# A change to a kernel

A Trainium2 kernel in raw Bass. Each change is traced through the code before it is run; then its result is given, and at the end why.

## The inputs

From the reference program:

~~~python
kernel_name = 'mk_decoder_preln_d2_seqx_r8_6da7cf'
~~~

The reference program's inputs, by name, type and shape:

~~~text
x: float32 [16, 128, 128]
ctx_1024: float32 [16, 128, 128]
L0_attn_mask: bool [256, 256]
L0_attn_Wq: float32 [128, 128]
L0_attn_Wk: float32 [128, 128]
L0_attn_Wv: float32 [128, 128]
L0_attn_Wout: float32 [128, 128]
L0_xattn_w_out: float32 [128, 128]
L0_xattn_b_out: float32 [128]
L0_ffn_W_exp: float32 [128, 512]
L0_ffn_b_exp: float32 [512]
L0_ffn_up_weights: float32 [9, 256, 2, 2]
L0_ffn_up_bias: float32 [512]
L0_ffn_down_weights: float32 [9, 256, 2, 2]
L0_ffn_W_con: float32 [512, 128]
L0_ffn_b_con: float32 [128]
L0_ffn_down_bias: float32 [128]
L1_attn_W_Q: float32 [512, 128]
L1_attn_W_K: float32 [512, 128]
L1_attn_W_V: float32 [512, 128]
L1_attn_W_g_w: float32 [512, 128]
L1_attn_W_g_b: float32 [512]
L1_attn_W_O: float32 [128, 512]
L1_attn_decay_log: float32 [8]
L1_xattn_Wq: float32 [128, 128]
L1_xattn_bq: float32 [128]
L1_xattn_Wk: float32 [128, 128]
L1_xattn_bk: float32 [128]
L1_xattn_Wv: float32 [128, 128]
L1_xattn_bv: float32 [128]
L1_xattn_Wo: float32 [128, 128]
L1_xattn_bo: float32 [128]
L1_ffn_Wr: float32 [128, 8]
L1_ffn_br: float32 [8]
L1_ffn_W1: float32 [8, 128, 512]
L1_ffn_b1: float32 [8, 512]
L1_ffn_W2: float32 [8, 512, 128]
L1_ffn_b2: float32 [8, 128]
~~~

## The kernel

This version passes the check below. Parts that the changes do not touch are left out, as marked.

~~~python
import numpy as np
from contextlib import ExitStack
import concourse.bass as bass
from concourse import mybir
FP32 = mybir.dt.float32
BF16 = mybir.dt.bfloat16
I32 = mybir.dt.int32
U32 = mybir.dt.uint32
ALU = mybir.AluOpType
ACT = mybir.ActivationFunctionType
AX = mybir.AxisListType
B = 16
T = 128
D = 128
EPS = 1e-5
G, J = 4, 4
DH = D // (G * J)
EARLY, LATE = slice(0, 12), slice(12, B)
class Core:
    def __init__(self, nc, ctx):
# ... lines 21 to 23 left out
        self.mean = self.sb("mean", [T, B, 1])
        self.rstd = self.sb("rstd", [T, B, 1])
        self.dev = self.sb("dev", [T, B])
        self.var = self.sb("var", [T, B])
# ... lines 28 to 31 left out
        self.ones = self.sb("ones", [128, 128])
# ... lines 33 to 35 left out
        self.bank = [ctx.enter_context(nc.psum_tensor(f"bank{i}", [128, 512], FP32)) for i in range(8)]
        self.layer_sems = []
    def sb(self, name, shape, dt=FP32):
        return self.ctx.enter_context(self.nc.sbuf_tensor(name, shape, dt))
# ... lines 40 to 42 left out
    def sems(self, layer, names):
        return [self.sem(f"{layer}_{n}") for n in names.split()]
# ... lines 45 to 48 left out
        self.sync, self.gpsimd, self.scalar, self.vector, self.tensor = sync, gpsimd, scalar, vector, tensor
def over(ap, n):
    p, m = ap.shape
# ... lines 52 to 64 stand in the diff
        .then_inc(s_var, 1)
def inverse_deviation(core, pool, seqs, s_var, s_rstd, n=0):
    pool.wait_ge(s_var, 6 * (n + 1))
    pool.tensor_tensor(core.var[:, seqs], core.var[:, seqs], core.eps[:, seqs], ALU.add).then_inc(s_rstd, 1)
    pool.wait_ge(s_rstd, 2 * n + 1)
    pool.tensor_tensor(core.rstd[:, seqs, 0], core.var[:, seqs], core.neg_half[:, seqs], ALU.pow)\
        .then_inc(s_rstd, 1)
def normalise(core, dve, dst, b):
    return dve.tensor_scalar(dst, core.x[:, b, :], core.mean[:, b, :], core.rstd[:, b, :],
                             ALU.subtract, ALU.mult)
class AttnMem:
    def __init__(self, core, part):
        def sb(name, shape, dt=FP32):
            return part.enter_context(core.nc.sbuf_tensor(name, shape, dt))
# ... lines 79 to 94 left out
        self.wq, self.wk, self.wv = (sb(f"at_{w}", [D, D]) for w in ("wq", "wk", "wv"))
        self.ctx = sb("at_ctx", [T, B, D])
        self.bias = sb("at_bias", [T, D])
Q = 4
K_SLOTS = 3
GROUPS = B // Q
V = 2 * B
LO, HI = 5, 4
def spin(core, pe, bank, n):
    for _ in range(n):
        pe.matmul(bank[:, 0:128], core.ident_b[:, :], core.ident_b[:, :], start=True, stop=True)
# ... lines 106 to 133 left out
def attention(core, m, f, lin, a, sems, then):
# ... lines 135 to 139 left out
     col_made, biased, up_done, gelu_done, down_done, ff_done, ff_stat) = sems.at
# ... lines 141 to 145 left out
    scale = float(DH) ** -0.5
# ... lines 147 to 164 left out
    def var_at(i):
        g, late = divmod(i - 6, Q)
# ... lines 167 to 169 left out
    def rows(g):
# ... lines 171 to 185 left out
        for dst, src in ((lin.gap, "c_gap"), (lin.tri, "c_tri"), (lin.gate_bias, "gate_bias_col")):
# ... lines 187 to 202 left out
        for dst, src in ((lin.wq, "lin_WqT"), (lin.wk, "lin_WkT"), (lin.wv, "lin_WvT"), (lin.wg, "lin_WgT")):
# ... lines 204 to 225 left out
    def gpsimd(pool):
        def inverse(vg):
            seqs = slice(Q * (vg % GROUPS), Q * (vg % GROUPS) + Q)
# ... lines 229 to 243 left out
        def residual(g):
            seqs = slice(Q * (g % GROUPS), Q * (g % GROUPS) + Q)
# ... lines 246 to 249 left out
        def values(g):
            seqs = slice(Q * (g - GROUPS), Q * (g - GROUPS) + Q)
# ... lines 252 to 255 left out
        def fold(step):
# ... lines 257 to 268 left out
            else:
                pool.wait_ge(folded, step)
                dst, one, two = fold_views(row, f.part, forward=not down)
                pool.tensor_tensor(dst, one, two, ALU.add).then_inc(folded, 1)
        def fold_bias(stage):
# ... lines 274 to 282 left out
            dst, one, two = fold_views(row, part, forward=True)
# ... lines 284 to 300 left out
        step = 0
# ... lines 302 to 340 left out
    def scalar(act):
        def normalise(s):
            g, b = s // Q, s % B
            if s % Q == 0:
                act.wait_ge(rstd, 3 * (g + 1))
                if g >= 2:
                    act.wait_ge(x_res, g - 1)
            act.activation(m.n[:, g % 2, s % Q, :], core.x[:, b, :], ACT.Identity,
                           bias=m.shift[:, b:b + 1], scale=core.rstd[:, b, :]).then_inc(normed, 1)
        def copy_round(r):
# ... lines 351 to 363 left out
            else:
                if kind == "k" and g >= 2:
                    act.wait_ge(k_made, Q * (g - 1))
                dst = m.kT if kind == "k" else m.q
# ... lines 368 to 375 left out
        def copy_mix(i):
            cols = slice(0 if i - 1 < V else 2, 3 if i >= 2 else 2)
# ... lines 378 to 429 left out
    def vector(dve):
        def vary(vg):
            seqs = slice(Q * (vg % GROUPS), Q * (vg % GROUPS) + Q)
            st, dev, var = core.stats[:, seqs, :], core.dev[:, seqs], core.var[:, seqs]
            mean = core.mean[:, seqs, 0]
# ... lines 435 to 459 left out
        def finish(s):
            b = s % B
            dve.wait_ge(mixed, s + 2)
            if s % Q == 0:
                dve.wait_ge(x_res, s // Q + 1)
            dve.tensor_tensor(core.x[:, b, :], bank_o[:, 2 * T:3 * T], core.x[:, b, :], ALU.add)\
                .then_inc(x_done, 1)
# ... lines 467 to 495 left out
        ones = m.v[:, :, :, :, :].rearrange("p s b h w -> p (s b h w)")\
# ... lines 497 to 743 left out
class FoldMem:
    def __init__(self, core, part):
        sb = core.sb
        def sb_part(name, shape):
            return part.enter_context(core.nc.sbuf_tensor(name, shape, FP32))
# ... lines 749 to 753 left out
        self.out_bias = sb("fo_out_bias", [T, 2, D])
# ... lines 755 to 775 left out
        sb = core.sb
        self.wq, self.wk, self.wv, self.wg = (sb(f"li_{w}", [D, C4 * 128]) for w in ("wq", "wk", "wv", "wg"))
        self.wo = sb("li_wo", [128, C4, D])
# ... lines 779 to 784 left out
NH5 = 16
D5 = D // NH5
TOP = 4
REAL, CORR, CROSS, EVEN, ODD, BACK, TURNED = range(7)
BH = B * NH5
HALVES = BH // 128
class AutoMem:
    def __init__(self, core):
        sb = core.sb
        self.dft = sb("au_dft", [T, 7, T])
        self.wq, self.wk, self.wv, self.wo = (sb(f"au_{w}", [D, D]) for w in ("wq", "wk", "wv", "wo"))
        self.bias = [sb(f"au_bias_{w}", [T, Q, D]) for w in ("q", "k", "v")]
        self.out_bias = sb("au_out_bias", [T, D])
# ... lines 798 to 804 left out
    def load(self, sp, a):
        sp.dma_start(self.dft[:, :, :], a["c_dft"].rearrange("p (k t) -> p k t", k=7)).then_inc(self.loaded, 16)
        for dst, src in ((self.wq, "auto_WqT"), (self.wk, "auto_WkT"), (self.wv, "auto_WvT"), (self.wo, "auto_WoT"),
                         (self.iota, "c_iota")):
            sp.dma_start(dst[:, :], a[src]).then_inc(self.loaded, 16)
        sp.dma_start(self.out_bias[:, :], a["L1_xattn_bo"].partition_broadcast(T)).then_inc(self.loaded, 16)
# ... lines 811 to 813 left out
        for dst, src in zip(self.bias, ("L1_xattn_bq", "L1_xattn_bk", "L1_xattn_bv")):
            for i in range(Q):
                sp.dma_start(dst[0:1, i, :], a[src].unsqueeze(0)).then_inc(self.loaded, 16)
    def make_constants(self, pool):
        for t in self.bias:
            pool.memset(t[:, :, :], 0.0).then_inc(self.zeroed, 1)
    def scale_biases(self, pool):
        pool.wait_ge(self.loaded, 16 * (7 + 3 * Q))
        for t in self.bias:
            pool.tensor_scalar(t[0:1, :, :], t[0:1, :, :], float(T), None, ALU.mult).then_inc(self.scaled, 1)
        pool.wait_ge(self.scaled, 3)
def linear_and_correlation(core, m, au, ro, a, ctx, then):
    nc = core.nc
    (s_var, s_rstd, stat, au_early, au_early_rstd, normed, turned, n_copied, k_proj, q_proj, gate_proj, v_proj,
     clipped, raised, tanhed, v_copied, zeroed, phi_done, a_done, decayed, num_done, den_done, den_copied,
     inv_done, weighed, gated, out_done, x_done) = core.sems(
        "li",
        "var rstd stat au_var au_rstd normed turned n_copied k_proj q_proj gate_proj v_proj clipped "
# ... lines 832 to 845 stand in the diff
    bank_den = bank_a[0][:, 0:2 * T]
    ro_var, ro_rstd = then.s_var, then.s_rstd
    half = H4 // 2
# ... lines 849 to 851 left out
    dft, wq, wk, wv, wo, iota, cx = au.dft, au.wq, au.wk, au.wv, au.wo, au.iota, au.ctx
    bias, out_bias, ctx_loaded = au.bias, au.out_bias, au.ctx_loaded
    bank_zz, bank_c = (core.bank[0], core.bank[6]), (core.bank[0], core.bank[6])
    bank_kk, bank_qq = (core.bank[3], core.bank[7]), (core.bank[2], core.bank[1])
    bank_vv = (core.bank[5], core.bank[4])
    def four(ap):
        return ap.rearrange("p (i d) -> p i d", i=Q)
    def sb(name, shape, dt=FP32):
        return ctx.enter_context(nc.sbuf_tensor(name, shape, dt))
    y_even, oT = sb("au_y", [T, B, D]), sb("au_oT", [D, 2, 2 * T])
# ... lines 862 to 875 left out
    q_sp, k_sp5 = sb("au_q_sp", [T, 2, Q, D]), sb("au_k_sp5", [T, 2, Q, D])
    q_turned = sb("au_q_turned", [T, 2, Q, D])
    prod = sb("au_prod", [T, 2, 2, Q, D])
    v_sp = sb("au_v_sp", [T, B, D])
    spec = sb("au_spec", [T, 2, B, NH5])
    corr = sb("au_corr", [128, HALVES, T])
    top_v = sb("au_top_v", [128, HALVES, 8])
    top_i = sb("au_top_i", [128, HALVES, 8], U32)
    lag = sb("au_lag", [128, HALVES, 8])
# ... lines 885 to 898 stand in the diff
        for g in range(2, groups):
            sp.wait_ge(transformed, Q * (g - 1))
            au.load_ctx(sp, a, g)
    def dve_first(dve):
        dve.wait_ge(s_rstd, 2)
        normalise(core, dve, n[:, :], 0).then_inc(normed, 1)
    def vector(dve):
        def prepare(b):
            dve.wait_ge(turned, b)
            normalise(core, dve, n[:, :], b).then_inc(normed, 1)
# ... lines 909 to 931 left out
        def finish(b):
            dve.wait_ge(out_done, b + 1)
            dve.tensor_tensor(core.x[:, b, :], bank_z[:, 0:D], core.x[:, b, :], ALU.add).then_inc(x_done, 1)
            dve.wait_ge(x_done, b + 1)
            dve.bn_stats(core.stats[:, b, :], core.x[:, b, :]).then_inc(stat, 1)
        def step(b, first=False, left=2):
# ... lines 938 to 942 left out
            if not first:
                finish(b - 1)
# ... lines 945 to 952 left out
        dve.wait_ge(s_rstd, 2 * groups)
        step(0, first=True)
        for b in range(1, B - 2):
            step(b)
# ... lines 957 to 1012 stand in the diff
        dve.wait_ge(w_sum, 1)
        dve.reciprocal(w_inv[:, :], w_tot[:, :]).then_inc(w_sum, 1)
        dve.wait_ge(w_sum, 2)
        dve.tensor_tensor(w[:, :, :], w[:, :, :], w_inv[:, :].unsqueeze(2).to_broadcast([128, HALVES, TOP]),
                          ALU.mult).then_inc(w_sum, 1)
        dve.wait_ge(w_sum, 3)
        dve.wait_ge(coded, 2)
        for i in range(HALVES):
            for k in range(TOP):
                dve.tensor_scalar(pick[:, i, k, :], iota[:, :], lag[:, i, k:k + 1], w[:, i, k:k + 1],
                                  ALU.is_equal, ALU.mult).then_inc(kernels, 1)
        count = HALVES * TOP
        for step in (2, 1):
            dve.wait_ge(kernels, count)
            dve.tensor_tensor(pick[:, :, 0:step, :], pick[:, :, 0:step, :], pick[:, :, step:2 * step, :],
                              ALU.add).then_inc(kernels, 1)
# ... lines 1029 to 1050 stand in the diff
        def gate(b):
            pool.wait_ge(weighed, b + 1)
            pool.wait_ge(inv_done, b + 1)
            halves = yT[:, :, :].rearrange("p (r k) t -> p r k t", r=2)
            pool.tensor_tensor(halves, halves, inv[:, :, :].unsqueeze(2).to_broadcast([128, 2, 2, T]), ALU.mult)\
                .then_inc(gated, 1)
        for b in range(B - 2):
            gate(b)
            if b == 1:
                au.scale_biases(pool)
        inverse_deviation(core, pool, EARLY, au_early, au_early_rstd)
# ... lines 1062 to 1089 stand in the diff
    def scalar(act):
        def turn(b):
            act_turn(act, b, bank_v)
        def features(b):
            for i, (proj, bank, clip, ex) in enumerate(((k_proj, bank_k, clip_k, exp_k),
                                                        (q_proj, bank_q, clip_q, exp_q))):
                act.wait_ge(proj, b + 1)
                act.activation(clip[:, :, :], by_chunk(bank[:, :]), ACT.Relu, scale=-1.0)\
                    .then_inc(clipped, 1)
                act.wait_ge(clipped, 2 * b + i + 1)
                act.activation(ex[:, :, :], clip[:, :, :], ACT.Exp, scale=-1.0).then_inc(raised, 1)
        def denominators(b, first=False):
# ... lines 1102 to 1106 left out
            act.activation(den[:, :, :], bank_den.rearrange("p (r t) -> p r t", r=2), ACT.Identity,
                           bias=den_eps[:, :], scale=2.0).then_inc(den_copied, 1)
        def values(b):
            act.wait_ge(v_proj, b + 1)
            act.activation(v[:, :, :], bank_v[:, :].rearrange("p (h w) -> p h w", h=H4), ACT.Copy)\
                .then_inc(v_copied, 1)
        def gates(b, first=False):
# ... lines 1114 to 1116 left out
            for c in range(C4):
                ins = act.activation(tanh[:, c, :], bank_g[:, c * T:(c + 1) * T], ACT.Tanh,
                                     bias=m.gate_bias[:, c:c + 1], scale=0.5)
# ... lines 1120 to 1134 left out
        def copy_transforms(b):
            act.wait_ge(transformed, b + 1)
            if b >= 2:
                act.wait_ge(projected, b - 1)
            act.activation(z[:, b % 2, :], bank_zz[b % 2][:, 0:2 * T], ACT.Copy).then_inc(z_copied, 1)
        def copy_values(g):
            act.wait_ge(projected, Q * (g + 1))
            act.activation(v_sp[:, Q * g:Q * g + Q, :], four(bank_vv[g % 2][:, :]), ACT.Copy).then_inc(v_copied5, 1)
# ... lines 1143 to 1149 stand in the diff
        for b in range(B):
            copy_transforms(b)
            if b == 0:
# ... lines 1153 to 1157 left out
        exchange(groups - 1)
        copy_values(groups - 1)
        for i in range(HALVES):
            act.wait_ge(corr_done, i + 1)
            act.activation(corr[:, i, :], bank_c[i][:, 0:T], ACT.Copy, scale=1.0 / D5)\
                .then_inc(corr_copied, 1)
        act.wait_ge(coded, 1)
# ... lines 1165 to 1174 stand in the diff
                act.wait_ge(wo_done, 2 * (i - 1))
# ... lines 1176 to 1181 stand in the diff
        mm.then_inc(proj, 1)
    def pe_turn(pe):
        pe.wait_ge(normed, 1)
        pe.transpose(bank_k[:, 0:T], n[:, :], core.ident[:, :]).then_inc(turned, 1)
    def pe_keys(pe):
        pe.wait_ge(m.loaded, 80)
        pe.wait_ge(n_copied, 1)
        pe_project(pe, m.wk, bank_k, k_proj)
    def pe_queries(pe):
        pe_project(pe, m.wq, bank_q, q_proj)
# ... lines 1192 to 1194 left out
    def tensor(pe):
        def turn(b):
            pe.wait_ge(v_copied, b)
            pe.wait_ge(normed, b + 1)
            pe.transpose(bank_v[:, 0:T], n[:, :], core.ident[:, :]).then_inc(turned, 1)
        def project_kq(b):
            pe.wait_ge(n_copied, b + 1)
# ... lines 1202 to 1208 left out
        def attend(b, first=False):
# ... lines 1210 to 1212 left out
            for c in range(C4):
                for r in range(2):
                    rows = slice(64 * r, 64 * r + 64)
# ... lines 1216 to 1236 left out
        def out(b, first=False):
            pe.wait_ge(gated, b + 1)
            if not first:
                pe.wait_ge(x_done, b)
            for c in range(C4):
                mm = pe.matmul(bank_z[:, 0:D], yT[:, c, :], m.wo[:, c, :],
                               start=(c == 0), stop=(c == C4 - 1))
            mm.then_inc(out_done, 1)
        def step(b, first=False, second=False, left=2):
# ... lines 1246 to 1258 left out
        step(0, first=True)
        step(1, second=True)
# ... lines 1261 to 1263 left out
        def transform(b):
            g, i = b // Q, b % Q
            if b >= 2:
                pe.wait_ge(z_copied, b - 1)
            pe.wait_ge(ctx_loaded[g % 2], 16 * (g // 2 + 1))
            pe.matmul(bank_zz[b % 2][:, T:2 * T], cx[:, g % 2, i, :], dft[:, REAL, :], start=True, stop=True)
# ... lines 1270 to 1284 stand in the diff
                pe.wait_ge(v_copied5, g - 1)
            pe.matmul(bank_vv[g % 2][:, i * D:(i + 1) * D], z[:, b % 2, T:2 * T], wv[:, :], start=True, stop=True)\
                .then_inc(projected, 1)
        attend(B - 1)
        transform(0)
        out(B - 2)
# ... lines 1291 to 1309 stand in the diff
            pe.wait_ge(summed, groups // HALVES * (i + 1))
            for k in range(2):
                mm = pe.matmul(bank_c[i][:, 0:T],
                               spec[:, k, seqs * i:seqs * (i + 1), :].rearrange("p b h -> p (b h)"),
                               dft[:, CORR + k, :], start=(k == 0), stop=(k == 1))
# ... lines 1315 to 1321 stand in the diff
        spin(core, pe, core.bank[7], 14)
        pe.wait_ge(kernels, HALVES * TOP + 2)
        for i in range(HALVES):
            mm = pe.transpose(core.bank[4][:, i * 128:(i + 1) * 128], pick[:, i, 0, :], core.ident[:, :])
        mm.then_inc(k_turned, 1)
        spin(core, pe, core.bank[7], 6)
        pe.wait_ge(k_copied, 1)
        for r in range(2):
            pe.matmul(core.bank[5 + r][:, 0:BH], dft[:, EVEN + r, :], kern_t[:, :], start=True, stop=True)\
# ... lines 1331 to 1338 stand in the diff
                for k, y5 in enumerate((y_even, y_odd)):
                    mm = pe.matmul(core.bank[p % 2][:, i * T:(i + 1) * T], y5[:, 2 * p + i, :], dft[:, BACK + k, :],
                                   start=(k == 0), stop=(k == 1))
            mm.then_inc(o_done, 1)
        def wo_out(p):
# ... lines 1344 to 1356 stand in the diff
                inverse(p + 1)
            wo_out(p)
        then.pe_turn(pe, 0)
    programs = Programs(sync, gpsimd, scalar, vector, tensor)
    programs.s_var, programs.s_rstd = s_var, s_rstd
    programs.dve_first, programs.act_turn = dve_first, act_turn
    programs.pe_turn, programs.pe_keys, programs.pe_queries = pe_turn, pe_keys, pe_queries
    programs.pe_values_and_gate = pe_values_and_gate
    return programs
# ... lines 1366 to 1370 left out
PAIRS = E6 // 2
TILES = 5
SHARED = 2
ROW = D + E6
# ... lines 1375 to 1385 left out
class RouteMem:
    def __init__(self, core):
        sb = core.sb
# ... lines 1389 to 1392 left out
        self.earlier = sb("ro_earlier", [128, 128])
# ... lines 1394 to 1400 left out
        self.loaded, = core.sems("rc", "loaded")
    def load(self, sp, a):
        for dst, src in ((self.wr, a["L1_ffn_Wr"]), (self.br, a["L1_ffn_br"].partition_broadcast(T)),
# ... lines 1404 to 1407 left out
            sp.dma_start(dst[:, :], src).then_inc(self.loaded, 16)
# ... lines 1409 to 1413 left out
def experts(core, m, a, out, ctx, sems):
    nc = core.nc
    groups = B // Q
    table = nc.dram_tensor("mo_table", (B * T + B, ROW), FP32, kind="Internal").ap()
    planes = nc.dram_tensor("mo_planes", (PLANE_ROWS, D), FP32, kind="Internal").ap()
    by_token = planes[0:T * KINDS * B, :].rearrange("(t k b) d -> t k b d", k=KINDS, b=B)
# ... lines 1420 to 1428 stand in the diff
    x_in = core.sems("mo", " ".join(f"x_in{e}" for e in range(E6)))
    fetched = sems.resumed[30:34]
# ... lines 1431 to 1433 left out
    def places(e):
        if e % 2 == 0:
            return ((0, slice(0, 128), slice(0, 128)), (1, slice(0, 128), slice(128, 256)),
                    (SHARED, slice(0, REST), slice(256, CAP)))
        return ((SHARED, slice(64, 64 + REST), slice(0, REST)), (3, slice(0, 128), slice(64, 192)),
                (4, slice(0, 128), slice(192, 320)))
    def columns(e):
        return slice(0, CAP) if e % 2 == 0 else slice(320, 640)
# ... lines 1442 to 1445 left out
    def sb(name, shape, dt=FP32):
        return ctx.enter_context(nc.sbuf_tensor(name, shape, dt))
# ... lines 1448 to 1473 left out
    rows = sb("mo_rows", [128, PAIRS, TILES, ROW])
# ... lines 1475 to 1486 left out
    def fetch(eng, g):
        seqs = slice(Q * g, Q * g + Q)
# ... lines 1489 to 1553 left out
    def scalar(act):
# ... lines 1555 to 1567 left out
        def bias(e):
# ... lines 1569 to 1571 left out
            for r, (tile, at, _) in enumerate(places(e)):
                ins = act.activation(gb2[at, e % 2, r, :], b2[at, e, :], ACT.Copy,
                                     scale=rows[at, e // 2, tile, D + e:D + e + 1])
            ins.then_inc(biased.sem, 1)
        copy_x(0)
        bias(0)
        for e in range(E6):
            for c in range(CH6):
                act.wait_ge(*up_done(CH6 * e + c + 1))
                act.activation(h[:, c, 0:width(e)], bank_up[c % 2][:, 0:width(e)], ACT.Silu,
                               bias=b1[:, e, c:c + 1]).then_inc(silu_done.sem, 1)
            if e + 1 < E6:
                copy_x(e + 1)
                bias(e + 1)
        act.wait_ge(*warmed(1))
        act.wait_ge(stored, 16 * PAIRS * TILES)
        for g in range(1, groups, 2):
            fetch(act, g)
        for g in range(1, groups, 2):
# ... lines 1591 to 1597 stand in the diff
            mm = pe.transpose(bank_n[g % 2][:, i * T:(i + 1) * T], n[:, Q * g + i, 0:D], core.ident[:, :])
        mm.then_inc(turned, 1)
    def tensor(pe):
        def logit(g):
            pe.wait_ge(n_copied, g + 1)
            for b in range(Q * g, Q * g + Q):
                mm = pe.matmul(bank_l[:, b * E6:(b + 1) * E6], nT[:, g % 2, b % Q * T:(b % Q + 1) * T],
                               wr[:, :], start=True, stop=True)
# ... lines 1606 to 1619 stand in the diff
                pe.wait_ge(*reached_done(len(PIECES) * i + k + 1))
                for b in range(seqs.start, seqs.stop):
# ... lines 1622 to 1625 left out
            spin(core, pe, core.bank[7], 12)
# ... lines 1627 to 1635 left out
        pe.matmul(bank_c[:, 1:2], earlier_b[:, :], ranks[:, 1, T - 1:T], start=False, stop=True)\
            .then_inc(summed, 1)
        pe.wait_ge(slotted, 5)
        pe.transpose(bank_n[0][:, 0:128], slots[:, :], core.ident[:, :]).then_inc(slots_turned, 1)
# ... lines 1640 to 1682 left out
        pe.wait_ge(coded, 6)
        for e in range(3):
            mapping(e)
            spin(core, pe, core.bank[7], 16 if e < 2 else 10)
        turn_x(0)
        spin(core, pe, core.bank[7], 6)
# ... lines 1689 to 1699 left out
                turn_x(e + 1)
            down(e, 3)
# ... lines 1702 to 1708 stand in the diff
            nonlocal steps
            steps += 1
# ... lines 1711 to 1713 left out
        for dst, src in ((lanes_b, lanes), (same_b, same), (earlier_b, earlier), (spare_b, spare)):
            dve.tensor_copy(dst[:, :], src[:, :]).then_inc(cast.sem, 1)
        dve.wait_ge(*logits(groups))
        dve.wait_ge(step, done(dve.tensor_tensor(
            p[:, :, :], bank_l[:, 0:B * E6].rearrange("t (b e) -> t b e", b=B), over(br[:, :], B), ALU.add)))
        dve.wait_ge(step, done(dve.tensor_reduce(red[:, :], p[:, :, :], AX.X, ALU.max)))
        dve.tensor_tensor(p[:, :, :], p[:, :, :], per_token(red[:, :]), ALU.subtract).then_inc(centred.sem, 1)
        dve.wait_ge(*centred(1))
        dve.wait_ge(step, done(dve.scalar_tensor_tensor(
            out=tmp[:, :, :], in0=p[:, :, :], scalar=0.0, in1=per_expert(iota[:, :]),
            op0=ALU.is_equal, op1=ALU.mult)))
        dve.wait_ge(step, done(dve.tensor_reduce(red[:, :], tmp[:, :, :], AX.X, ALU.min)))
        dve.wait_ge(step, done(dve.tensor_tensor(pick[0][:, :, :], per_expert(iota[:, :]),
                                                 per_token(red[:, :]), ALU.is_equal)))
        dve.wait_ge(step, done(dve.scalar_tensor_tensor(
            out=flat(tmp), in0=flat(pick[0]), scalar=-FAR, in1=flat(p), op0=ALU.mult, op1=ALU.add)))
        dve.wait_ge(step, done(dve.tensor_reduce(red[:, :], tmp[:, :, :], AX.X, ALU.max)))
        second = done(dve.tensor_tensor(tmp[:, :, :], tmp[:, :, :], per_token(red[:, :]), ALU.is_equal))
# ... lines 1732 to 1807 left out
        def mark(e):
            if e >= 2:
                dve.wait_ge(*mapped(e - 1))
            for k in range(2):
                seqs = slice(B // 2 * k, B // 2 * k + B // 2)
# ... lines 1813 to 1829 left out
        def gate(e):
# ... lines 1831 to 1833 left out
            for r, (tile, at, _) in enumerate(places(e)):
                dve.scalar_tensor_tensor(out=y[at, e // 2, tile, :], in0=y_bank(tile)[at, 0:D],
                                         scalar=rows[at, e // 2, tile, D + e:D + e + 1],
                                         in1=gb2[at, e % 2, r, :], op0=ALU.mult, op1=ALU.add)\
# ... lines 1838 to 1847 left out
        for g in range(groups):
            seqs = slice(Q * g, Q * g + Q)
            dve.wait_ge(*fetched[g](16))
            dve.tensor_tensor(core.x[:, seqs, :], core.x[:, seqs, :], got[:, 0, seqs, :], ALU.add)\
                .then_inc(x_part.sem, 1)
            dve.wait_ge(*x_part(g + 1))
            dve.tensor_tensor(core.x[:, seqs, :], core.x[:, seqs, :], got[:, 1, seqs, :], ALU.add)\
                .then_inc(x_done.sem, 1)
# ... lines 1856 to 1861 stand in the diff
        core = Core(nc, ctx)
        lin = LinMem(core)
# ... lines 1864 to 1867 left out
        sems = AttnSems(core)
        with ExitStack() as part:
            part.enter_context(nc.sbuf_tensor("last_y", [T, B * D + 4 * T], FP32))
            third = experts(core, ro, a, out, part, sems)
        with ExitStack() as part:
            second = linear_and_correlation(core, lin, au, ro, a, part, third)
        first = attention(core, m, f, lin, a, sems, second)
# ... lines 1875 to 1900 left out
def _constants():
# ... lines 1902 to 1914 left out
    turned = weight * np.where(second[:, None], -cos, sin)
    turned[64] = 0
# ... lines 1917 to 2004 left out
~~~

## The check

Each version is built for the chip and then run in the instruction-level simulator with its race detector on. The run must end, and the outputs must be finite and agree with the reference within bounds. A version can fail by a data race, a semaphore race, a deadlock, NaN or inf, wrong values, a read of memory that it has not written, or a refusal by the build. The simulator fills memory that was never written with NaN and refuses most reads of bytes that still belong to an earlier tile. The race detector takes semaphore waits and drains, with what follows from them, as order. Queue order serves between TensorE's matmuls and transposes, except in the row-tile case below; on another engine it does not order a compute instruction's write after an earlier compute instruction's read, whatever the distance. It also counts as data races, when nothing orders them, two engines on one PSUM bank and 32-partition quadrant, reads included; two matmuls from different row tiles of one tiling mode into one bank and quadrant; and two Pool instructions in which different Q7 cores both read or both write the same 16 partitions, the cores being counted from each operand's start partition. A wait on an engine's compute instruction covers its earlier compute instructions. Most reads of SBUF or PSUM bytes last written under another tensor's name are refused, padding included.

## Change 1, to the kernel above

~~~diff
--- before.py
+++ after.py
@@ -52,13 +52,13 @@
     return ap.unsqueeze(1).to_broadcast([p, n, m])
 def four_seqs(g):
     return slice(Q * g, Q * g + Q)
-def variance(core, dve, seqs, s_var, n=0):
+def variance(core, dve, seqs, s_var, n=0, half=0.5):
     st, mean, dev, var = core.stats[:, seqs, :], core.mean[:, seqs, 0], core.dev[:, seqs], core.var[:, seqs]
     dve.tensor_tensor(mean, st[:, :, 1], st[:, :, 4], ALU.add).then_inc(s_var, 1)
     dve.tensor_tensor(dev, st[:, :, 1], st[:, :, 4], ALU.subtract).then_inc(s_var, 1)
     dve.tensor_tensor(var, st[:, :, 2], st[:, :, 5], ALU.add).then_inc(s_var, 1)
     dve.wait_ge(s_var, 6 * n + 3)
-    dve.tensor_scalar(mean, mean, 0.5, None, ALU.mult).then_inc(s_var, 1)
+    dve.tensor_scalar(mean, mean, half, None, ALU.mult).then_inc(s_var, 1)
     dve.scalar_tensor_tensor(out=dev, in0=dev, scalar=0.25, in1=dev, op0=ALU.mult, op1=ALU.mult).then_inc(s_var, 1)
     dve.wait_ge(s_var, 6 * n + 5)
     dve.scalar_tensor_tensor(out=var, in0=var, scalar=1.0 / D, in1=dev, op0=ALU.mult, op1=ALU.add)\
@@ -832,14 +832,14 @@
         "raised tanhed v_copied zeroed phi_done a_done decayed num_done den_done den_copied "
         "inv_done weighed gated out_done x_done")
     (au_var, au_rstd, au_stat, au_normed, transformed, z_copied, projected, k_biased, q_biased, exchanged, crossed,
-     paired, v_copied5, v_biased, summed, corr_done, corr_copied, top, idx, coded, w_sum, w_exp,
-     kernels, k_turned, k_copied, k_spec, k_spec_copied, biased, y_even_done, y_odd_done, o_done,
-     o_copied, wo_done, au_x_done) = core.sems(
+     v_copied5, v_biased, summed, corr_done, corr_copied, ranked, coded, w_sum, w_exp,
+     kernels, k_turned, k_copied, k_spec, k_spec_copied, biased, y_even_done, y_odd_done, y_late_done, o_done,
+     o_copied, wo_done, au_x_done, moved) = core.sems(
         "au",
         "var rstd stat normed transformed z_copied projected k_biased q_biased exchanged crossed "
-        "paired v_copied v_biased summed corr_done corr_copied top idx coded w_sum w_exp kernels "
-        "k_turned k_copied k_spec k_spec_copied biased y_even_done y_odd_done o_done o_copied "
-        "wo_done x_done")
+        "v_copied v_biased summed corr_done corr_copied ranked coded w_sum w_exp kernels "
+        "k_turned k_copied k_spec k_spec_copied biased y_even_done y_odd_done y_late_done o_done "
+        "o_copied wo_done x_done moved")
     groups = B // Q
     bank_q, bank_k, bank_g, bank_v = core.bank[0], core.bank[6], core.bank[2], core.bank[3]
     bank_a, bank_num, bank_z = core.bank[4:6], core.bank[1], core.bank[7]
@@ -885,14 +885,17 @@
     w, w_tot, w_inv = sb("au_w", [128, HALVES, TOP]), sb("au_w_tot", [128, HALVES]), sb("au_w_inv", [128, HALVES])
     pick = sb("au_pick", [128, HALVES, TOP, T])
     kern_t = sb("au_kern_t", [T, BH])
-    k_sp = sb("au_k_sp", [T, 2, B, NH5])
+    k_sp = sb("au_k_sp", [T, B // 2, NH5])
     y_odd = sb("au_y_odd", [T, B, D])
-    def by_head(eng, dst, r, g, done):
+    def by_head(eng, dst, spectrum, g, done):
         seqs = slice(Q * g, Q * g + Q)
-        k = k_sp[:, r, seqs, :].rearrange("p b h -> p (b h)").unsqueeze(2).to_broadcast([T, Q * NH5, D5])
+        k = spectrum.unsqueeze(2).to_broadcast([T, Q * NH5, D5])
         eng.tensor_tensor(dst[:, seqs, :].rearrange("p i (h d) -> p (i h) d", d=D5),
                           v_sp[:, seqs, :].rearrange("p i (h d) -> p (i h) d", d=D5), k, ALU.mult)\
             .then_inc(done, 1)
+    def in_bank(r, g):
+        return core.bank[5 + r][:, Q * g * NH5:Q * (g + 1) * NH5]
+    wo_bank = (core.bank[2], core.bank[3], core.bank[7], core.bank[2])
     def sync(sp):
         au.load(sp, a)
         ro.load(sp, a)
@@ -957,56 +960,69 @@
         dve.wait_ge(stat, EARLY.stop)
         variance(core, dve, EARLY, au_early)
         step(B - 2, left=1)
-        def au_prepare(g, par):
-            for i in range(Q):
+        def au_prepare(g, par, which=slice(0, Q)):
+            for i in range(Q)[which]:
                 normalise(core, dve, n_au[:, par, i, :], Q * g + i).then_inc(au_normed, 1)
         def add_biases(g, par):
             dve.wait_ge(projected, Q * (g + 1))
             if g >= 2:
-                dve.wait_ge(paired, g - 1)
                 dve.wait_ge(exchanged, 2 * (g - 1))
             dve.tensor_tensor(q_sp[:, par, :, :], four(bank_qq[par][:, :]), bias[0][:, :, :], ALU.add)\
                 .then_inc(q_biased, 1)
             dve.tensor_tensor(k_sp5[:, par, :, :], four(bank_kk[par][:, :]), bias[1][:, :, :], ALU.add)\
                 .then_inc(k_biased, 1)
         def cross(g, par):
+            dve.wait_ge(q_biased, g + 1)
             dve.wait_ge(k_biased, g + 1)
+            dve.tensor_tensor(prod[:, par, 0, :, :], q_sp[:, par, :, :], k_sp5[:, par, :, :], ALU.mult)\
+                .then_inc(crossed, 1)
             dve.wait_ge(exchanged, 2 * (g + 1))
             dve.tensor_tensor(prod[:, par, 1, :, :], q_turned[:, par, :, :], k_sp5[:, par, :, :], ALU.mult)\
                 .then_inc(crossed, 1)
         def head_sums(g, par):
-            dve.wait_ge(crossed, g + 1)
-            dve.wait_ge(paired, g + 1)
+            dve.wait_ge(crossed, 2 * (g + 1))
             dve.tensor_reduce(spec[:, :, Q * g:Q * g + Q, :].rearrange("p k i h -> p k (i h)"),
                               prod[:, par, :, :, :].rearrange("p k i (h d) -> p k (i h) d", d=D5), AX.X, ALU.add)\
                 .then_inc(summed, 1)
+        def add_value_bias(k):
+            dve.wait_ge(v_copied5, 2 * (k + 1))
+            rows = v_sp[0:1, 2 * Q * k:2 * Q * (k + 1), :].rearrange("p (u i) d -> p u (i d)", u=2)
+            dve.tensor_tensor(rows, rows, bias[2][0:1, :, :].rearrange("p i d -> p (i d)").unsqueeze(1)
+                              .to_broadcast([1, 2, Q * D]), ALU.add).then_inc(v_biased, 1)
         dve.wait_ge(au_early_rstd, 2)
-        au_prepare(0, 0)
+        au_prepare(0, 0, slice(0, 1))
         decay(B - 1)
+        au_prepare(0, 0, slice(1, Q))
         finish(B - 2)
+        au_prepare(1, 1)
         weigh(B - 1)
         invert(B - 1)
-        finish(B - 1)
-        dve.wait_ge(stat, B)
-        variance(core, dve, LATE, au_var)
-        au_prepare(1, 1)
-        dve.wait_ge(au_rstd, 2)
         for g in range(groups):
-            add_biases(g, g % 2)
-            if g + 2 < groups:
-                dve.wait_ge(transformed, Q * (g + 1))
-                au_prepare(g + 2, g % 2)
-            cross(g, g % 2)
-            head_sums(g, g % 2)
+            par = g % 2
+            if g == 1:
+                dve.wait_ge(au_rstd, 2)
+                dve.wait_ge(transformed, 2 * Q)
+                au_prepare(3, 1)
+            add_biases(g, par)
+            if g == 0:
+                finish(B - 1)
+                dve.wait_ge(stat, B)
+                variance(core, dve, LATE, au_var)
+                dve.wait_ge(transformed, Q)
+                au_prepare(2, 0)
+            cross(g, par)
+            head_sums(g, par)
         for i in range(HALVES):
             dve.wait_ge(corr_copied, i + 1)
-            dve.max(top_v[:, i, :], corr[:, i, :]).then_inc(top, 1)
-        dve.wait_ge(top, HALVES)
+            dve.max(top_v[:, i, :], corr[:, i, :]).then_inc(ranked, 1)
+            if i == 0:
+                add_value_bias(0)
+        dve.wait_ge(ranked, HALVES)
         for i in range(HALVES):
-            dve.max_index(top_i[:, i, :], top_v[:, i, :], corr[:, i, :]).then_inc(idx, 1)
+            dve.max_index(top_i[:, i, :], top_v[:, i, :], corr[:, i, :]).then_inc(ranked, 1)
         dve.tensor_tensor(w[:, :, :], top_v[:, :, 0:TOP], top_v[:, :, 0:1].to_broadcast([128, HALVES, TOP]),
                           ALU.subtract).then_inc(coded, 1)
-        dve.wait_ge(idx, HALVES)
+        dve.wait_ge(ranked, 2 * HALVES)
         dve.tensor_copy(lag[:, :, :], top_i[:, :, :]).then_inc(coded, 1)
         dve.wait_ge(w_exp, 1)
         dve.tensor_reduce(w_tot[:, :], w[:, :, :], AX.X, ALU.add).then_inc(w_sum, 1)
@@ -1029,22 +1045,28 @@
             count += 1
         def au_finish(g):
             dve.wait_ge(wo_done, Q * (g + 1))
-            dve.tensor_tensor(core.x[:, Q * g:Q * g + Q, :], four(core.bank[2 + g % 2][:, :]),
+            dve.tensor_tensor(core.x[:, Q * g:Q * g + Q, :], four(wo_bank[g][:, :]),
                               core.x[:, Q * g:Q * g + Q, :], ALU.add).then_inc(au_x_done, 1)
             dve.wait_ge(au_x_done, g + 1)
             for b in range(Q * g, Q * g + Q):
                 dve.bn_stats(core.stats[:, b, :], core.x[:, b, :]).then_inc(au_stat, 1)
+        add_value_bias(1)
+        dve.wait_ge(v_biased, 2)
+        dve.wait_ge(k_spec, 1)
+        by_head(dve, y_even, in_bank(0, 0), 0, y_even_done)
+        dve.wait_ge(k_spec, 2)
         dve.wait_ge(k_spec_copied, 1)
-        dve.wait_ge(v_biased, groups)
+        by_head(dve, y_odd, in_bank(1, 0), 0, y_odd_done)
+        by_head(dve, y_even, in_bank(0, 1), 1, y_even_done)
+        by_head(dve, y_odd, in_bank(1, 1), 1, y_odd_done)
+        for g in (2, 3):
+            by_head(dve, y_even, in_bank(0, g), g, y_even_done)
         for g in range(groups):
-            by_head(dve, y_even, 0, g, y_even_done)
-        dve.wait_ge(biased, B)
-        for g in range(groups):
+            if g == groups - 1:
+                dve.wait_ge(biased, Q)
             au_finish(g)
             dve.wait_ge(au_stat, Q * (g + 1))
-            variance(core, dve, four_seqs(g), ro_var, g)
-            if g >= 1:
-                then.dve_prepare(dve, g - 1)
+            variance(core, dve, four_seqs(g), ro_var, g, half=-0.5)
         then.dve_prepare(dve, groups - 1)
     def gpsimd(pool):
         au.make_constants(pool)
@@ -1062,28 +1084,22 @@
         gate(B - 2)
         gate(B - 1)
         inverse_deviation(core, pool, LATE, au_var, au_rstd)
-        for g in range(groups):
-            par = g % 2
-            pool.wait_ge(k_biased, g + 1)
-            if g >= 2:
-                pool.wait_ge(summed, g - 1)
-            pool.tensor_tensor(prod[:, par, 0, :, :], q_sp[:, par, :, :], k_sp5[:, par, :, :], ALU.mult)\
-                .then_inc(paired, 1)
-            pool.wait_ge(v_copied5, g + 1)
-            pool.tensor_tensor(v_sp[0:1, Q * g:Q * g + Q, :], v_sp[0:1, Q * g:Q * g + Q, :], bias[2][0:1, :, :],
-                               ALU.add).then_inc(v_biased, 1)
         pool.wait_ge(au_normed, B)
-        with pool.Fori(0, B) as b:
+        for b in range(B - Q, B):
             pool.tensor_tensor(core.x[:, b, :], core.x[:, b, :], out_bias[:, :], ALU.add).then_inc(biased, 1)
-        pool.wait_ge(k_spec_copied, 2)
-        pool.wait_ge(v_biased, groups)
-        for g in range(groups):
-            by_head(pool, y_odd, 1, g, y_odd_done)
-        pool.wait_ge(y_odd_done, groups)
-        pool.wait_ge(y_even_done, groups)
+        pool.wait_ge(biased, Q)
+        pool.wait_ge(k_spec_copied, 1)
+        pool.wait_ge(v_biased, 2)
+        for g in (2, 3):
+            by_head(pool, y_odd, k_sp[:, Q * (g - 2):Q * (g - 1), :].rearrange("p b h -> p (b h)"), g, y_late_done)
+        pool.wait_ge(y_late_done, 2)
         then.pool_first(pool)
         for g in range(groups):
             inverse_deviation(core, pool, four_seqs(g), ro_var, ro_rstd, g)
+            if g < groups - 1:
+                pool.wait_ge(ro_rstd, 2 * (g + 1))
+                pool.tensor_tensor(core.dev[:, four_seqs(g)], core.mean[:, four_seqs(g), 0],
+                                   core.rstd[:, four_seqs(g), 0], ALU.mult).then_inc(moved, 1)
     def act_turn(act, b, bank=bank_k):
         act.wait_ge(turned, b + 1)
         act.activation(nT[:, :], bank[:, 0:T], ACT.Copy).then_inc(n_copied, 1)
@@ -1143,7 +1159,7 @@
         def exchange(g):
             act.wait_ge(q_biased, g + 1)
             if g >= 2:
-                act.wait_ge(crossed, g - 1)
+                act.wait_ge(crossed, 2 * (g - 1))
             for r in range(2):
                 act.activation(q_turned[64 * r:64 * r + 64, g % 2, :, :], q_sp[64 - 64 * r:128 - 64 * r, g % 2, :, :],
                                ACT.Copy).then_inc(exchanged, 1)
@@ -1165,10 +1181,9 @@
         act.activation(w[:, :, :], w[:, :, :], ACT.Exp).then_inc(w_exp, 1)
         act.wait_ge(k_turned, 1)
         act.activation(kern_t[:, :], core.bank[4][:, 0:BH], ACT.Copy).then_inc(k_copied, 1)
-        for r in range(2):
-            act.wait_ge(k_spec, r + 1)
-            act.activation(k_sp[:, r, :, :], core.bank[5 + r][:, 0:BH].rearrange("p (b h) -> p b h", b=B),
-                           ACT.Copy).then_inc(k_spec_copied, 1)
+        act.wait_ge(k_spec, 2)
+        act.activation(k_sp[:, :, :], core.bank[6][:, BH // 2:BH].rearrange("p (b h) -> p b h", h=NH5), ACT.Copy)\
+            .then_inc(k_spec_copied, 1)
         def copy_o(i):
             act.wait_ge(o_done, i + 1)
             if i >= 2:
@@ -1176,6 +1191,15 @@
             act.activation(oT[:, i % 2, :], core.bank[i % 2][:, 0:2 * T], ACT.Copy).then_inc(o_copied, 1)
         for i in range(B // 2):
             copy_o(i)
+            if i >= 5:
+                g, late = divmod(2 * (i - 5), Q)
+                if late == 0:
+                    act.wait_ge(moved, g + 1)
+                then.act_prepare(act, slice(Q * g + late, Q * g + late + 2))
+        for b in range(6, 12, 2):
+            if b % Q == 0:
+                act.wait_ge(moved, b // Q + 1)
+            then.act_prepare(act, slice(b, b + 2))
     def pe_project(pe, w, bank, proj):
         for c in range(C4):
             mm = pe.matmul(bank[:, c * T:(c + 1) * T], w[:, c * 128:(c + 1) * 128], nT[:, :], start=True, stop=True)
@@ -1270,15 +1294,18 @@
             pe.wait_ge(au_normed, b + 1)
             pe.matmul(bank_zz[b % 2][:, 0:T], n_au[:, g % 2, i, :], dft[:, REAL, :], start=True, stop=True)\
                 .then_inc(transformed, 1)
-        def project_kq5(b):
+        def project_qk5(b):
             g, i = b // Q, b % Q
             cols = slice(i * D, (i + 1) * D)
             pe.wait_ge(z_copied, b + 1)
             if i == 0 and g >= 2:
+                pe.wait_ge(q_biased, g - 1)
+            pe.matmul(bank_qq[g % 2][:, cols], z[:, b % 2, 0:T], wq[:, :], start=True, stop=True)
+            if i == 0 and g >= 2:
                 pe.wait_ge(k_biased, g - 1)
-                pe.wait_ge(q_biased, g - 1)
+            if i == 0 and g == 1:
+                pe.wait_ge(x_done, B)
             pe.matmul(bank_kk[g % 2][:, cols], z[:, b % 2, T:2 * T], wk[:, :], start=True, stop=True)
-            pe.matmul(bank_qq[g % 2][:, cols], z[:, b % 2, 0:T], wq[:, :], start=True, stop=True)
         def project_v5(b):
             g, i = b // Q, b % Q
             if i == 0 and g >= 2:
@@ -1291,19 +1318,17 @@
         denominator(B - 1)
         numerator(B - 1)
         transform(1)
-        for b in range(Q):
-            project_kq5(b)
-            project_v5(b)
-            transform(b + 2)
-            if b == 1:
-                out(B - 1)
-        pe.wait_ge(gated, B)
-        pe.wait_ge(x_done, B)
-        for b in range(Q, B):
-            project_kq5(b)
+        for b in range(B):
+            project_qk5(b)
             project_v5(b)
             if b + 2 < B:
                 transform(b + 2)
+            if b == Q - 1:
+                out(B - 1)
+        def out_biases(g):
+            pe.matmul(wo_bank[g][:, :].rearrange("p (i d) -> p i d", i=Q), core.ones[0:1, :],
+                      out_bias[0:1, :].unsqueeze(1).to_broadcast([1, Q, D]), start=True, stop=False,
+                      skip_group_check=True)
         pe.wait_ge(z_copied, B)
         for i in range(HALVES):
             seqs = B // HALVES
@@ -1315,7 +1340,10 @@
             mm.then_inc(corr_done, 1)
             if i == 0:
                 pe.wait_ge(k_biased, groups)
-            spin(core, pe, core.bank[7], 12)
+                out_biases(0)
+                out_biases(1)
+            else:
+                spin(core, pe, core.bank[7], 12)
         pe.wait_ge(kernels, 1)
         spin(core, pe, core.bank[7], 16)
         pe.wait_ge(kernels, 5)
@@ -1331,8 +1359,9 @@
                 .then_inc(k_spec, 1)
         def inverse(p):
             if p % 2 == 0:
-                pe.wait_ge(y_even_done, p // 2 + 1)
-                pe.wait_ge(y_odd_done, p // 2 + 1)
+                g = p // 2
+                pe.wait_ge(y_even_done, g + 1)
+                pe.wait_ge(*((y_odd_done, g + 1) if g < 2 else (y_late_done, g - 1)))
             if p >= 2:
                 pe.wait_ge(o_copied, p - 1)
             for i in range(2):
@@ -1344,13 +1373,11 @@
             pe.wait_ge(o_copied, p + 1)
             for b in (2 * p, 2 * p + 1):
                 g, i = b // Q, b % Q
-                if i == 0 and g >= 2:
-                    pe.wait_ge(au_x_done, g - 1)
-                pe.matmul(core.bank[2 + g % 2][:, i * D:(i + 1) * D], oT[:, p % 2, (b % 2) * T:(b % 2 + 1) * T],
-                          wo[:, :], start=True, stop=True).then_inc(wo_done, 1)
-        spin(core, pe, core.bank[7], 16)
-        pe.wait_ge(y_even_done, 1)
-        spin(core, pe, core.bank[7], 4)
+                if i == 0 and g == groups - 1:
+                    pe.wait_ge(au_x_done, 1)
+                pe.matmul(wo_bank[g][:, i * D:(i + 1) * D], oT[:, p % 2, (b % 2) * T:(b % 2 + 1) * T],
+                          wo[:, :], start=(g == groups - 1), stop=True, skip_group_check=True).then_inc(wo_done, 1)
+        out_biases(2)
         inverse(0)
         for p in range(B // 2):
             if p + 1 < B // 2:
@@ -1420,9 +1447,10 @@
     wr, br, iota, trial_bits, same, earlier, lanes, lane, place, kinds, spare, b1, b2 = (
         m.wr, m.br, m.iota, m.trial_bits, m.same, m.earlier, m.lanes, m.lane, m.place, m.kinds, m.spare, m.b1, m.b2)
     (made, s_var, s_rstd, normed, turned, n_copied, step, levelled, summed, slotted, slots_turned, split,
-     coded, stored) = core.sems(
+     coded, stored, last_normed) = core.sems(
         "mo",
-        "made var rstd normed turned n_copied step levelled summed slotted slots_turned split coded stored")
+        "made var rstd normed turned n_copied step levelled summed slotted slots_turned split coded stored "
+        "last_normed")
     (w_in0, w_in1, cleared, t_out, x_out, logits, centred, expd, cast, reached_done, compared, flagged,
      flags_turned, scanned, up_done, silu_done, down_done, biased, y_done, x_turned, x_copied, marked, mapped,
      read_back, indexed, warmed, x_part, x_done, kind_step, kind_done) = sems.resumed[:30]
@@ -1591,7 +1619,7 @@
             store(act, g)
         act.wait_ge(*x_out(16 * groups))
     def pe_turn(pe, g):
-        pe.wait_ge(normed, Q * (g + 1))
+        pe.wait_ge(*((normed, Q * (g + 1)) if g < groups - 1 else (last_normed, Q)))
         if g >= 2:
             pe.wait_ge(n_copied, g - 1)
         for i in range(Q):
@@ -1606,14 +1634,14 @@
             mm.then_inc(logits.sem, 1)
         pe.wait_ge(m.loaded, 16 * 13)
         for g in range(groups):
-            spin(core, pe, core.bank[7], 8)
+            spin(core, pe, core.bank[0], 8)
             if g + 1 < groups:
                 pe_turn(pe, g + 1)
-            spin(core, pe, core.bank[7], 5)
+            spin(core, pe, core.bank[0], 5)
             logit(g)
             if g + 2 < groups:
                 pe.wait_ge(s_rstd, 2 * (g + 2))
-                spin(core, pe, core.bank[7], 10)
+                spin(core, pe, core.bank[0], 10)
         pe.wait_ge(made, 1)
         for i in range(ROUNDS):
             for k, seqs in enumerate(PIECES):
@@ -1702,7 +1730,12 @@
     def dve_prepare(dve, g):
         dve.wait_ge(s_rstd, 2 * (g + 1))
         for b in range(Q * g, Q * g + Q):
-            normalise(core, dve, n[:, b, 0:D], b).then_inc(normed, 1)
+            dve.tensor_scalar(n[:, b, 0:D], core.x[:, b, :], core.mean[:, b, :], core.rstd[:, b, :],
+                              ALU.add, ALU.mult).then_inc(last_normed, 1)
+    def act_prepare(act, seqs):
+        for b in range(seqs.start, seqs.stop):
+            act.activation(n[:, b, 0:D], core.x[:, b, :], ACT.Identity, bias=core.dev[:, b:b + 1],
+                           scale=core.rstd[:, b, :]).then_inc(normed, 1)
     def vector(dve):
         steps = 0
         def done(ins):
@@ -1856,6 +1889,7 @@
     programs = Programs(sync, gpsimd, scalar, vector, tensor)
     programs.s_var, programs.s_rstd = s_var, s_rstd
     programs.dve_prepare, programs.pe_turn, programs.pool_first = dve_prepare, pe_turn, pool_first
+    programs.act_prepare = act_prepare
     return programs
 def decoder(nc, a, out):
     with ExitStack() as ctx:
~~~

### Trace

1. The diff in order:
   - `variance` gains `half`.
   - The semaphore lists drop paired/top/idx and add ranked/y_late_done/moved. `mo` adds last_normed.
   - `k_sp` shrinks to [T,8,16]. `by_head` takes a spectrum, and `in_bank` and `wo_bank` are new.
   - DVE: `au_prepare` is split and moved, the `prod[:, par, 0]` product moves into `cross`, `add_value_bias` is new, and six `by_head` calls read PSUM.
   - DVE: `au_finish` uses `wo_bank`, and ro means are negated.
   - Pool: the products and value bias go, bias is added only for b 12..15, late `y_odd` stays, and `moved` is new.
   - ACT: `exchange` count, one spectrum copy, `act_prepare`.
   - PE: q before k, `out(B-1)` later, `out_biases` into banks 2, 3, 7, and accumulation in `wo_out`.
   - Experts: `pe_turn` waits, spins in bank 0, last group by ADD.

2. Semaphore names. The `au` tuple has 34 targets: 11 to `crossed`, 20 to `w_exp`, 30 to `o_done`, then 4. The string also has 34 words in the same order. `mo` has 15 and 15. The total grows by one. The rest of the count is left out.

3. Sign of the mean. For ro, mean becomes -mu. Pool computes `core.dev` = -mu*rstd, and ACT gives x*rstd + dev, the normalised value. Group 3 gives (x + (-mu))*rstd. Both are correct. Does Pool overwrite `dev` while DVE reads it? `inverse_deviation` waits `6 * (n + 1)`, past the last reader. Closed.

4. `cross`, g=0..3. Each g adds two to `crossed`, and `head_sums` waits 2,4,6,8. `exchange(2)` waits 2 and `exchange(3)` waits 4, the last readers of that `q_turned` slot.
   Does writing `prod[:, par, 0]` at g=2 race with the reduce of g=0 on the same engine? `dve.wait_ge(q_biased, g + 1)` is met by `add_biases(2)`, issued after that reduce, and a wait covers earlier instructions.
   `q_sp` and `k_sp5` at g=2: `head_sums(0)` waited on `crossed`, covering the DVE readers. `exchanged` 2 covers ACT. Closed.

5. Order of preparation. `au_normed` goes 1, 4 after `decay`, 8 with group 1, 12 at g=0 and 16 at g=1.
   PE: `transform(0)` needs 1, available before `decay(B-1)`. `transform(5)` at b=3 needs 6, available. `out(B-1)` then waits `gated` 16 and `x_done` 15. DVE reaches `finish(B-1)` after `projected` 4, which PE gives at b=3 before `out(B-1)`. `transform(8)` at b=6 needs 9. DVE makes it after `transformed` 4.
   `au_prepare(3, 1)` waits `transformed` 8, from b=5. `project_qk5(4)` waits `x_done` 16, given before `cross(0)`. No cycle.

6. Banks in the moved projections. At b=4, q goes to bank 1 (`bank_num`) and v to bank 4. PE has already waited `gated` 16 inside `out(B-1)`, following the weighing and inversion. k goes to bank 7 after `x_done` 16, the reader of `bank_z`. Reuse at g=2,3 waits `q_biased`/`k_biased` 1,2. Closed.

7. `out_biases`. Banks 2 and 3 are written after `k_biased` 4, which also covers the earlier q reads. Each start=True matmul covers all 512 columns, so the bits are set; per the Trainium skill on PSUM, a later matmul without the flag adds. No start=True matmul enters banks 2, 3 or 7 before `wo_out` finishes with each first use: kernels use 4, 5, 6 and inverses use 0, 1. Bank 7 spins precede `out_biases(2)`.
   Group 3 reuses bank 2 after `au_x_done` 1 with start=True, and its bias comes from Pool, waited by `biased` 4. K=1 and K=128 are different tiling modes. `out_bias` was loaded before `scale_biases`, which precedes the early rstd, hence `au_normed` on PE. The writer of `core.ones` is left out.

8. Spectra. DVE reads bank 5 after `k_spec` 1 while PE writes bank 6: different banks. Bank 6 is read by DVE only after `k_spec_copied` 1, so ACT has left it. `tensor_tensor` has one PSUM input, which is legal. `k_sp` holds b 8..15, and Pool's g=2,3 take rows 0:4 and 4:8. `y_odd_done` reaches 2 and `y_late_done` 2, and `inverse(4)`, `inverse(6)` wait 1, 2. Correct.

9. Value bias. `add_value_bias(0)` waits `v_copied5` 2 and (1) waits 4, covering rows 0:8 and 8:16. `v_biased` 2 guards DVE and Pool. Shapes are [1,2,512] on both sides. `ranked` goes 2, then 4, all by DVE in order.

10. ACT tail. At i=5,6,7 the slices are 0:2, 2:4, 4:6 with `moved` 1 and 2. Then 6:8, 8:10 (`moved` 3), 10:12, so `normed` = 12. `moved` 1 needs `wo_done` 4, thus `o_copied` 2; `moved` 2 needs `o_copied` 4. Both are earlier on ACT. No cycle. `pe_turn` waits 4, 8, 12 and then `last_normed` 4.

11. Bank 0 spins. PE reaches them after `o_copied` 8, so ACT no longer reads bank 0. The move also keeps PE off bank 7 while `au_finish(2)` reads it. The assignment of `bank_n` and `bank_l` is left out.

12. Removed waits before `pool_first`: `y_odd_done` and `y_even_done` at groups. Experts' buffers share addresses with this part after `last_y`. Could `pool_first` write over `v_sp` while DVE still reads it for `y_even` 2,3? Pool now knows only `v_biased` 2 and its own `y_late_done` 2. Its targets are left out, so this stays open. `prod`, `spec`, `pick`, `kern_t` and `k_sp` have no DVE reader left by then. `n` is written by ACT only after `moved` 1, behind all `by_head` calls.

13. Weighing. Every printed count, sign, bank and slot agrees. The riskiest access is `pool_first` beside DVE's last `v_sp` reads, and no printed line shows an overlap. For the accumulating `wo_out` the closing line is `pe.wait_ge(k_biased, groups)` before `out_biases(0)`. The forecast is a pass, with a data race as the remaining danger.

Verdict before the run: it passes the check (chance of passing: 68 in 100).

### Result

The version passed the check. It also gave the right result on a Trainium2 chip.

## Why change 1 passed

A near version failed with a data race:

~~~text
PsumBankConflict: PSUM bank conflict (core 0): PE WRITE(bank7) and the earlier DVE READ(bank7) both use PSUM bank 7, partitions 0-31, and nothing orders them: the earlier instruction is DVE instruction #670 and engine PE is only synchronized with DVE instructions through #658.
Prior Instruction I-3136 : DVE TensorTensor wait:S[au_wo_done]>=12 out=[dt.float32@x_set+1024:[[2048, 128], [1, 512]]] in=[dt.float32@bank7_set:[[512, 128], [1, 512]], dt.float32@x_set+1024:[[2048, 128], [1, 512]]] op=AluOpType.add  update:S[au_x_done]++1
[cut]
~~~

From that version to this one:

~~~diff
--- before.py
+++ after.py
@@ -1635,12 +1635,12 @@
         pe.wait_ge(m.loaded, 16 * 13)
         for g in range(groups):
-            spin(core, pe, core.bank[7], 8)
+            spin(core, pe, core.bank[0], 8)
             if g + 1 < groups:
                 pe_turn(pe, g + 1)
-            spin(core, pe, core.bank[7], 5)
+            spin(core, pe, core.bank[0], 5)
             logit(g)
             if g + 2 < groups:
                 pe.wait_ge(s_rstd, 2 * (g + 2))
-                spin(core, pe, core.bank[7], 10)
+                spin(core, pe, core.bank[0], 10)
         pe.wait_ge(made, 1)
         for i in range(ROUNDS):
~~~

The easiest place to break is bank 7. `wo_bank = (core.bank[2], core.bank[3], core.bank[7], core.bank[2])` puts group 2's output there, and `au_finish(2)` reads it on DVE. After `then.pe_turn(pe, 0)`, PE goes into the experts' `tensor`, whose spins start with no wait on that read. `pe_turn` for groups 0 to 2 waits on `normed`, which ACT raises. ACT waits for `moved`, and `moved` 1 and 2 come from Pool after the variances of groups 0 and 1, both earlier on DVE than `au_finish(2)`.

The line that keeps it right is `spin(core, pe, core.bank[0], 8)`, with its two companions. Bank 0's last reader before it is `copy_o` on ACT, and `wo_out` has waited `pe.wait_ge(o_copied, p + 1)` up to 8.

The near version has `core.bank[7]` in those three lines. Its message names a PE write to bank 7 against a DVE `TensorTensor` with `wait:S[au_wo_done]>=12`, reading `bank7_set` and writing `x_set+1024`. That is `au_finish(2)`: Q * 3 = 12. PE was synchronized with DVE only through #658, and the read is #670. The deciding rule is in the check and the message: two engines on one bank and quadrant must be ordered. The Trainium skill's PSUM page states the same hazard for the chip.

The trace in hindsight. The forecast was right. Step 11 decided it: it names both `au_finish(2)` on bank 7 and the `o_copied` 8 that frees bank 0. Step 7 is false in "No start=True matmul enters banks 2, 3 or 7 before `wo_out` finishes with each first use": after `out_biases(0)` and `out_biases(1)`, `spin(core, pe, core.bank[7], 12)` and later spins enter bank 7, as the step's own next sentence, on the bank 7 spins, admits. Banks 2 and 3 hold. The pass settles the doubt of step 12 about `pool_first`, the unseen writer of `core.ones` in step 7, and the unseen `bank_n` and `bank_l` of step 11, which rested on left-out lines.

To carry over. When a change gives a PSUM bank a new late reader, list the warm-up matmuls that still write that bank, those of the next stage too, and check that PE waits on something after that read.
